# A change to a kernel

A Trainium2 kernel in Tile. Each change is traced through the code before it is run; then its result is given, and at the end why.

## The inputs

From the reference program:

~~~python
kernel_name = 'mk_adj_resnorm_d2_adj_1024_38a92d'
def setup_inputs(seed: int = 0):
    np.random.seed(seed)
    _w = jnp.asarray
    def _rec_inputs():
        import jax
        import jax.numpy as jnp
        _gk = jax.random.key(seed)
        x = -0.0003929 + 0.9999 * jax.random.normal(jax.random.fold_in(_gk, 1), (32, 512, 1024), jnp.float32)
        _w = (1.0 + jnp.arange(512, dtype=jnp.float32)) ** -0.5
        _w = _w / _w.mean()
        _pij = jnp.clip(0.0625 * _w[:, None] * _w[None, :], 0.0, 1.0)
        _a = jax.random.uniform(jax.random.fold_in(_gk, 2), (512, 512)) < _pij
        _a = jnp.logical_or(_a, jnp.swapaxes(_a, -1, -2))
        _a = jnp.logical_or(_a, jnp.eye(512, dtype=bool))
        _af = _a.astype(jnp.float32)
        _af = _af * jax.random.uniform(jax.random.fold_in(_gk, 3), (512, 512), jnp.float32, 0.05, 0.198159)
        adj = _af
        return x, adj
    x, adj = _rec_inputs()
    def _L0_gnn_setup():
        import jax, jax.numpy as jnp
        import numpy as np
        NEG_SLOPE = 0.01
        key = jax.random.key(seed)
        k1, k2, k3, k4, k5 = jax.random.split(key, 5)
        B, C, N, O = (32, 512, 1024, 512)
        x = jax.random.normal(k1, (B, C, N), dtype=jnp.float32)
        wq = jax.random.normal(k2, (C,), dtype=jnp.float32) * (1.0 / np.sqrt(C))
        wk = jax.random.normal(k3, (C,), dtype=jnp.float32) * (1.0 / np.sqrt(C))
        wm = jax.random.normal(k4, (O, C), dtype=jnp.float32) * (1.0 / np.sqrt(C))
        bm = jax.random.normal(k5, (O,), dtype=jnp.float32) * 0.01
        return {'x': x, 'wq': wq, 'wk': wk, 'wm': wm, 'bm': bm}
    _L0_gnn_all = _L0_gnn_setup()
    _L0_gnn_in = {k: v for k, v in _L0_gnn_all.items() if k in ('wq', 'wk', 'bm', )}
    del _L0_gnn_all
    def _L1_gnn_setup():
        import jax, jax.numpy as jnp
        import numpy as np
        DIM = 199
        K_HOP = 3
        def _khop_support(n, k):
            A = np.eye(n, dtype=np.float64)
            idx = np.arange(n)
            A[idx, (idx + 1) % n] = 1.0
            A[(idx + 1) % n, idx] = 1.0
            S = np.linalg.matrix_power(A, k)
            return (S > 0).astype(np.float32)
        key = jax.random.key(seed)
        kx, kk = jax.random.split(key)
        batch, n, f = (256, DIM, 1024)
        x = jax.random.normal(kx, (batch, n, f), dtype=jnp.float32)
        support = jnp.asarray(_khop_support(n, K_HOP))
        limit = float(np.sqrt(6.0 / (n + n)))
        kernel = jax.random.uniform(kk, (n, n), minval=-limit, maxval=limit, dtype=jnp.float32)
        bias = jnp.zeros((f,), dtype=jnp.float32)
        return {'x': x, 'support': support, 'kernel': kernel, 'bias': bias}
    _L1_gnn_all = _L1_gnn_setup()
    _L1_gnn_in = {k: v for k, v in _L1_gnn_all.items() if k in ('bias', )}
    del _L1_gnn_all
    return {
        "x": x,
        "adj": adj,
        "L0_gnn_wq": _L0_gnn_in["wq"],
        "L0_gnn_wk": _L0_gnn_in["wk"],
        "L0_gnn_bm": _L0_gnn_in["bm"],
        "L1_gnn_bias": _L1_gnn_in["bias"],
    }
~~~

## The kernel

This version passes the check below.

~~~python
from contextlib import ExitStack
import concourse.bass as bass
import concourse.tile as tile
from concourse import mybir
from concourse.masks import make_identity
from concourse._compat import with_exitstack
F32 = mybir.dt.float32
BF16 = mybir.dt.bfloat16
I8 = mybir.dt.int8
U32 = mybir.dt.uint32
AF = mybir.ActivationFunctionType
ALU = mybir.AluOpType
AX = mybir.AxisListType
NEG_SLOPE = 0.01
EPS = 1e-5
TINY = 2.0**-126
FAR = -1e30
@with_exitstack
def gat_gcn_resnorm_kernel(
    ctx: ExitStack,
    tc: tile.TileContext,
    x: bass.AP,
    adj: bass.AP,
    wq: bass.AP,
    wk: bass.AP,
    bm: bass.AP,
    bias: bass.AP,
    out: bass.AP,
):
    nc = tc.nc
    P = 128
    B, C, N = x.shape
    CT = C // P
    NT = N // P
    H = 512
    NH = N // H
    CE = C // 2 + 1
    ZW = C + 2
    G = P // 2
    RH = 60
    R = 2 * RH
    NB = N // R + 1
    LAST = N - (NB - 1) * R
    TL = 48
    NS = 2 * ((NB - 1) * RH + TL)
    const = ctx.enter_context(tc.tile_pool(name="const", bufs=1))
    xpool = ctx.enter_context(tc.tile_pool(name="xpool", bufs=12))
    tpool = ctx.enter_context(tc.tile_pool(name="tpool", bufs=2))
    ypool = ctx.enter_context(tc.tile_pool(name="ypool", bufs=4))
    vpool = ctx.enter_context(tc.tile_pool(name="vpool", bufs=4))
    junk = ctx.enter_context(tc.tile_pool(name="junk", bufs=1))
    small = ctx.enter_context(tc.tile_pool(name="small", bufs=3))
    ps_mm = ctx.enter_context(tc.tile_pool(name="ps_mm", bufs=3, space=bass.MemoryType.PSUM))
    ps_t = ctx.enter_context(tc.tile_pool(name="ps_t", bufs=1, space=bass.MemoryType.PSUM))
    dram = ctx.enter_context(tc.tile_pool(name="dram", bufs=1, space=bass.MemoryType.DRAM))
    ident = const.tile([P, P], F32, name="ident")
    make_identity(nc, ident)
    mhalf = const.tile([P, 1], F32, name="mhalf")
    nc.vector.memset(mhalf, -0.5)
    adj_sb = const.tile([P, CT, C], F32, name="adj_sb")
    nc.sync.dma_start(out=adj_sb, in_=adj.rearrange("(r p) c -> p r c", p=P))
    wq_sb = const.tile([P, CT], F32, name="wq_sb")
    nc.scalar.dma_start(out=wq_sb, in_=wq.rearrange("(t p) -> p t", p=P))
    wk_sb = const.tile([P, CT], F32, name="wk_sb")
    nc.scalar.dma_start(out=wk_sb, in_=wk.rearrange("(t p) -> p t", p=P))
    bm_sb = const.tile([P, CT], F32, name="bm_sb")
    nc.scalar.dma_start(out=bm_sb, in_=bm.rearrange("(t p) -> p t", p=P))
    bias_bc = const.tile([P, N], F32, name="bias_bc")
    nc.scalar.dma_start(out=bias_bc, in_=bias.partition_broadcast(P))
    tri = const.tile([P, 2, G], F32, name="tri")
    nc.vector.memset(tri, 1.0)
    for half in range(2):
        p0 = half * G
        nc.gpsimd.affine_select(
            out=tri[p0 : p0 + G, 0, :], in_=tri[p0 : p0 + G, 0, :], pattern=[[-2, G]],
            compare_op=ALU.is_ge, fill=0.0, base=half * RH, channel_multiplier=1,
        )
        nc.gpsimd.affine_select(
            out=tri[p0 : p0 + G, 1, :], in_=tri[p0 : p0 + G, 1, :], pattern=[[2, G]],
            compare_op=ALU.is_ge, fill=0.0, base=-2 - half * RH, channel_multiplier=-1,
        )
    nc.vector.memset(tri[:, :, 0:1], 1.0)
    for row, i in ((0, 0), (G, 1)):
        nc.vector.memset(tri[row : row + 1, i, :], 1.0)
        nc.vector.memset(tri[row : row + 1, 1 - i, :], 0.0)
    el = const.tile([P, 2], F32, name="el")
    nc.vector.memset(el[:, 0:1], 1.0)
    nc.vector.memset(el[:, 1:2], NEG_SLOPE)
    nc.vector.memset(el[0:1, :], 0.0)
    nc.vector.memset(el[G : G + 1, :], 0.0)
    nel = const.tile([P, 2], F32, name="nel")
    nc.vector.tensor_scalar(nel, el, -1.0, None, ALU.mult)
    first = const.tile([P, 2 * N - P], BF16, name="first")
    nc.vector.memset(first, TINY)
    nc.gpsimd.affine_select(
        out=first, in_=first, pattern=[[-1, 2 * N - P]], compare_op=ALU.is_ge,
        fill=0.0, base=N - P - 1, channel_multiplier=1,
    )
    zrow = const.tile([P, NT, ZW], F32, name="zrow")
    zs = const.tile([P, NB, ZW], F32, name="zs")
    nc.vector.memset(zs, 0.0)
    nc.vector.memset(zs[:, :, 0:1], FAR)
    nc.vector.memset(zs[:, :, C + 1 : ZW], 1.0)
    for row in (0, G):
        nc.vector.memset(zs[row : row + 1, :, C + 1 : ZW], 0.0)
    xs = {}
    def load(b, ct):
        xt = xpool.tile([P, N], F32, name=f"x_{b}_{ct}", tag="x")
        nc.sync.dma_start(out=xt, in_=x[b, ct * P : (ct + 1) * P, :])
        xs.setdefault(b, []).append(xt)
    for b in range(3):
        for ct in range(CT):
            load(b, ct)
    tdb = [dram.tile([3 * NS, ZW], F32, name=f"td{i}", tag=f"td{i}") for i in range(2)]
    for td in tdb:
        nc.sync.dma_start(
            out=td.rearrange("(s u) c -> s u c", u=3)[N:NS, 0, :], in_=zs[P + N - NS : P, 0, :]
        )
        odd = td.rearrange("(s w u) c -> s w (u c)", w=2, u=3)
        for r in range(0, NS // 2, P):
            n = min(P, NS // 2 - r)
            nc.sync.dma_start(
                out=odd[r : r + n, 1, ZW : 3 * ZW],
                in_=zs[0:n, 0:2, :].rearrange("p j c -> p (j c)"),
            )
    wmT = const.tile([P, CT, ZW], F32, name="wmT")
    for ct in range(CT):
        pt = ps_mm.tile([P, C], F32, name=f"pt_{ct}", tag="mm")
        for ot in range(CT):
            nc.tensor.transpose(
                pt[:, ot * P : (ot + 1) * P], adj_sb[:, ot, ct * P : (ct + 1) * P], ident
            )
        if ct % 2:
            nc.scalar.copy(wmT[:, ct, 1 : C + 1], pt)
        else:
            nc.vector.tensor_copy(wmT[:, ct, 1 : C + 1], pt)
    nc.vector.tensor_copy(wmT[:, :, 0], wq_sb)
    nc.vector.tensor_copy(wmT[:, :, C + 1], wk_sb)
    w1 = adj_sb
    nc.vector.tensor_tensor(w1, adj_sb, adj_sb, ALU.mult)
    for ct in range(CT):
        nc.vector.tensor_tensor(
            w1[:, ct, ct * P : (ct + 1) * P], w1[:, ct, ct * P : (ct + 1) * P], ident, ALU.add
        )
    lo, hi = slice(0, H), slice(H, N)
    nc.vector.tensor_tensor(bias_bc[:, hi], bias_bc[:, hi], bias_bc[:, lo], ALU.subtract)
    C2 = C // 2
    ws = const.tile([P, 3, CT // 2, C2], F32, name="ws")
    a11, a12 = w1[:, 0 : CT // 2, 0:C2], w1[:, CT // 2 : CT, 0:C2]
    a21, a22 = w1[:, 0 : CT // 2, C2:C], w1[:, CT // 2 : CT, C2:C]
    nc.vector.tensor_tensor(ws[:, 0], a21, a22, ALU.add)
    nc.vector.tensor_tensor(ws[:, 1], ws[:, 0], a11, ALU.subtract)
    nc.vector.tensor_tensor(ws[:, 2], a12, ws[:, 1], ALU.subtract)
    nc.vector.tensor_tensor(a21, a11, a21, ALU.subtract)
    quarters = {
        "A11": a11, "A12": a12, "A22": a22,
        "S1": ws[:, 0], "S2": ws[:, 1], "S3": a21, "S4": ws[:, 2],
    }
    lq = const.tile([P, 2 * NB * G], F32, name="lq")
    lw = lq.rearrange("p (k g) -> p k g", g=G)
    rows = const.tile([P, NT, 3 * ZW], F32, name="rows")
    room = {
        ("T1", 0): (5, 2), ("T2", 0): (5, 0), ("T2", 1): (5, 1),
        ("T1", 1): (6, 0), ("T3", 1): (6, 2), ("T3", 0): (6, 1),
        ("T4", 0): (7, 0), ("T4", 1): (7, 2),
    }
    info = {}
    ys = {}
    vs = {}
    ranks = {}
    due = {}
    us = {}
    ops = {}
    zps = {}
    tabs = {}
    tds = {}
    mixes = {}
    bws = {}
    qbs = {}
    tops = {}
    def project(b, nt, part):
        xb = xs[b]
        if part == 0:
            zps[b, nt] = ps_mm.tile([P, 2, H], F32, name=f"zp_{b}_{nt}", tag="mm")
        zp = zps[b, nt]
        for ct in range(part * CT // 2, (part + 1) * CT // 2):
            for h in range(2):
                nc.tensor.matmul(
                    zp[:, h, 0:CE],
                    xb[ct][:, nt * P : (nt + 1) * P],
                    wmT[:, ct, h * CE : (h + 1) * CE],
                    start=(ct == 0),
                    stop=(ct == CT - 1),
                )
        if part == 1:
            nc.scalar.copy(
                zrow[:, nt, :].rearrange("p (h c) -> p h c", h=2), zps.pop((b, nt))[:, :, 0:CE]
            )
    def peak(b):
        tops[b] = small.tile([P, 1], F32, name=f"q8_{b}", tag="q8")
        nc.vector.tensor_reduce(tops[b], zrow[:, :, 0], AX.X, ALU.max)
    def spread(b, to="lq"):
        pool, tag = (ps_mm, "mm") if to == "v" else (ps_t, "t")
        qb = pool.tile([P, N], F32, name=f"qb_{b}", tag=tag)
        for nt in range(NT):
            nc.tensor.transpose(
                qb[:, nt * P : (nt + 1) * P], zrow[:, nt, 0:1].to_broadcast([P, P]), ident
            )
        mx = ps_mm.tile([P, N], F32, name=f"mx_{b}", tag="mm")
        nc.tensor.transpose(mx[:, 0:P], tops.pop(b).to_broadcast([P, P]), ident)
        qmax = small.tile([P, 1], F32, name=f"qmax_{b}", tag="qmax")
        bw = small.tile([P, 2], F32, name=f"bw_{b}", tag="bw")
        nc.vector.tensor_reduce(qmax, mx[:, 0:P], AX.X, ALU.max)
        nc.vector.tensor_scalar(bw, nel, qmax, None, ALU.mult)
        if to == "v":
            qs = vpool.tile([P, N], F32, name=f"qs_{b}", tag="v")
            nc.scalar.copy(qs, qb)
            qb = qs
        elif to == "lq":
            qs = lq[:, 0:N]
            nc.scalar.copy(qs, qb)
        else:
            qs = qb
        kc = small.tile([P, NT], F32, name=f"kc_{b}", tag="kc")
        nc.vector.tensor_copy(kc, zrow[:, :, C + 1])
        nc.vector.memset(zrow[:, :, C + 1], 1.0)
        td = tdb[b % 2]
        rank = small.tile([P, NT], F32, name=f"rank_{b}", tag="rank")
        ranki = small.tile([P, NT], U32, name=f"ranki_{b}", tag="ranki")
        sgn = small.tile([P, NT], F32, name=f"sgn_{b}", tag="sgn")
        ranks[b] = (rank, ranki)
        tds[b] = td
        bws[b] = bw
        info[b] = (qs, kc, sgn, qmax)
        qbs[b] = qb
    def place(b, nt):
        rank, ranki = ranks[b]
        qs = qbs[b]
        o = N - P - nt * P
        lt = junk.tile([P, N], I8, name=f"lt_{b}_{nt}", tag="lt")
        nc.vector.scalar_tensor_tensor(
            lt, qs, zrow[:, nt, 0:1], first[:, o : o + N],
            ALU.subtract, ALU.is_lt, accum_out=rank[:, nt : nt + 1],
        )
        nc.vector.tensor_scalar(ranki[:, nt : nt + 1], rank[:, nt : nt + 1], 3.0, None, ALU.mult)
    def send(b, nt):
        td, ranki = tds[b], ranks[b][1]
        sc = nc.gpsimd.indirect_dma_start(
            out=td[:, :],
            out_offset=bass.IndirectOffsetOnAxis(ap=ranki[:, nt : nt + 1], axis=0),
            in_=zrow[:, nt, :],
            in_offset=None,
            bounds_check=3 * N - 3,
            oob_is_err=False,
        )
        tc.declare_no_dep(sc.ins, group=f"sc_{b}", reason="ranks are distinct")
        tc.add_to_no_dep_group(f"sc_{b}", sc.ins)
    def order(b, nt):
        place(b, nt)
        send(b, nt)
    def count(b, nt):
        qs, kc, sgn, qmax = info[b]
        sg = junk.tile([P, N], I8, name=f"sg_{b}_{nt}", tag="sg")
        nc.scalar.activation(
            sg, qs, AF.Sign, bias=kc[:, nt : nt + 1], accum_out=sgn[:, nt : nt + 1]
        )
    def share(b):
        qs, kc, sgn, qmax = info[b]
        half = small.tile([P, NT], U32, name=f"half_{b}", tag="half")
        nc.vector.tensor_scalar(half, sgn, -0.25, 0.25 * N - 0.25, ALU.mult, ALU.add)
        idx = small.tile([P, NT], U32, name=f"idx_{b}", tag="idx")
        nc.vector.tensor_scalar(idx, half, 2.0, None, ALU.mult)
        t = small.tile([P, 2, NT], F32, name=f"tk_{b}", tag="tk")
        nc.vector.tensor_scalar(t[:, 0, :], kc, qmax, 0.0, ALU.add, ALU.min)
        nc.vector.tensor_scalar(t[:, 1, :], kc, qmax, 0.0, ALU.add, ALU.max)
        tl = small.tile([P, NT], F32, name=f"tl_{b}", tag="tl")
        nc.vector.scalar_tensor_tensor(tl, t[:, 0, :], NEG_SLOPE, t[:, 1, :], ALU.mult, ALU.add)
        ac = small.tile([P, NT, 3], F32, name=f"ac_{b}", tag="ac")
        nc.scalar.activation(ac[:, :, 1], t[:, 0, :], AF.Exp, scale=1.0 - NEG_SLOPE)
        nc.scalar.activation(ac[:, :, 2], t[:, 1, :], AF.Exp, scale=NEG_SLOPE - 1.0)
        info[b] = (idx, ac, kc, tl)
    def fetch(b):
        zd = tds[b].rearrange("(s u) c -> s u c", u=3)
        full = zd[0 : (NB - 1) * R, 0, :].rearrange("(j q p) c -> q p j c", q=2, p=RH)
        for half in range(2):
            r = (NB - 1) * R + half * RH
            n = min(RH, N - r)
            nc.sync.dma_start(
                out=zs[half * G + 1 : half * G + 1 + n, NB - 1, :], in_=zd[r : r + n, 0, :]
            )
        for j0, j1 in ((0, 2), (NB - 2, NB - 1), (2, NB - 2)):
            for half in range(2):
                nc.sync.dma_start(
                    out=zs[half * G + 1 : half * G + 1 + RH, j0:j1, :],
                    in_=full[half, :, j0:j1, :],
                )
    def weigh(b, part):
        bw = bws[b]
        if part == 0:
            w = small.tile([P, 2, NB], F32, name=f"w_{b}", tag="w")
            tabs[b] = w
        w = tabs[b]
        some = ((NB - 2, NB), (0, 2)) if part == 0 else ((0, NB - 2), (2, NB))
        for i, (j0, j1) in enumerate(some):
            nc.scalar.activation(
                w[:, i, j0:j1], zs[:, j0:j1, 0], AF.Exp,
                bias=bw[:, i : i + 1], scale=el[:, i : i + 1],
            )
        for i, (j0, j1) in enumerate(some):
            if part == 1:
                j0, j1 = max(j0, 1), min(j1, NB - 1)
            k = j0 - 1 if i == 0 else NB - 1 + j0
            nc.vector.tensor_tensor(
                lw[:, k : k + j1 - j0],
                tri[:, i, :].unsqueeze(1).to_broadcast([P, j1 - j0, G]),
                w[:, i, j0:j1].unsqueeze(2).to_broadcast([P, j1 - j0, G]),
                ALU.mult,
            )
        if part == 1:
            ends = w.rearrange("p i j -> p (i j)")[:, 0 : 2 * NB : 2 * NB - 1]
            nc.vector.tensor_tensor(
                lw[:, 2 * NB - 2 :], tri, ends.unsqueeze(2).to_broadcast([P, 2, G]), ALU.mult
            )
    def table(b, step, by=nc.gpsimd, pool=ps_t):
        td = tds[b].rearrange("(s w u) c -> s w u c", w=2, u=3)
        tp = pool.tile([P, 2, H], F32, name=f"tp_{b}_{step}", tag="t" if pool is ps_t else "mm")
        js = (NB - 1 - step, step)
        ks = (js[0] - 1 if js[0] else 2 * NB - 2, 2 * NB - 1 if js[1] == NB - 1 else NB - 1 + js[1])
        for h in range(2):
            for i, j in enumerate(js):
                nc.tensor.matmul(
                    tp[i * G : (i + 1) * G, h, 0:CE], lw[:, ks[i], :],
                    zs[:, j, h * CE : (h + 1) * CE], start=True, stop=True,
                )
        ts = tpool.tile([P, ZW], F32, name=f"ts_{b}_{step}", tag="ts")
        nc.scalar.copy(ts.rearrange("p (h c) -> p h c", h=2), tp[:, :, 0:CE])
        for i, j in enumerate(js):
            to = j - 1 + 2 * i
            if 0 <= to < NB and i == 0:
                by.tensor_copy(zs[0:1, to, 1:ZW], ts[0:1, 1:ZW])
            elif 0 <= to < NB:
                nc.scalar.copy(zs[G : G + 1, to, 1:ZW], ts[G : G + 1, 1:ZW])
        for i, j in enumerate(js):
            n = RH if j < NB - 1 else TL
            nc.sync.dma_start(
                out=td[j * RH : j * RH + n, 0, 1 + i, :], in_=ts[i * G + 1 : i * G + 1 + n, :]
            )
    def pick(b, mt):
        idx = info[b][0]
        nc.gpsimd.indirect_dma_start(
            out=rows[:, mt, :],
            out_offset=None,
            in_=tds[b].rearrange("(s u) c -> s (u c)", u=3),
            in_offset=bass.IndirectOffsetOnAxis(ap=idx[:, mt : mt + 1], axis=0),
            bounds_check=N,
            oob_is_err=False,
        )
    def own(b, k0=0, k1=NT):
        idx, ac, kc, tl = info[b]
        if k0 == 0:
            g = rows.rearrange("p k (u c) -> p k u c", u=3)
            ra = small.tile([P, NT, 3], F32, name=f"ra_{b}", tag="ra")
            mixes[b] = (g, ra)
        g, ra = mixes[b]
        n, ks = k1 - k0, slice(k0, k1)
        t = small.tile([P, NT], F32, name=f"s_{b}_{k0}", tag="s")[:, 0:n]
        nc.vector.tensor_tensor(t, g[:, ks, 0, 0], kc[:, ks], ALU.add)
        nc.vector.scalar_tensor_tensor(t, t, NEG_SLOPE, t, ALU.mult, ALU.max)
        nc.vector.tensor_tensor(t, t, tl[:, ks], ALU.subtract)
        nc.scalar.activation(ac[:, ks, 0], t, AF.Exp)
    def norm(b, k0=0, k1=NT):
        idx, ac, kc, tl = info[b]
        g, ra = mixes[b]
        n, ks = k1 - k0, slice(k0, k1)
        den = small.tile([P, NT], F32, name=f"den_{b}_{k0}", tag="den")[:, 0:n]
        nc.vector.tensor_tensor(ra[:, ks], g[:, ks, :, C + 1], ac[:, ks], ALU.mult)
        nc.vector.tensor_reduce(den, ra[:, ks], AX.X, ALU.add)
        nc.vector.reciprocal(den, den)
        nc.vector.tensor_tensor(
            ra[:, ks], ac[:, ks], den.unsqueeze(2).to_broadcast([P, n, 3]), ALU.mult
        )
    def shares(b, k0=0, k1=NT):
        own(b, k0, k1)
        norm(b, k0, k1)
    def scale(b, some):
        g, ra = mixes[b]
        for k in some:
            u = g[:, k, 1, 1 : C + 1]
            nc.scalar.activation(u, u, AF.Copy, scale=ra[:, k, 1:2])
    def gain(b, some):
        g, ra = mixes[b]
        for k in some:
            u = g[:, k, 1, 1 : C + 1]
            for i in (2, 0):
                nc.vector.scalar_tensor_tensor(
                    u, g[:, k, i, 1 : C + 1], ra[:, k, i : i + 1], u, ALU.mult, ALU.add
                )
            us.setdefault(b, []).append(u)
    def stats(key, t):
        who = "_".join(str(i) for i in key)
        st = small.tile([P, NH, 6], F32, name=f"st_{who}", tag="st")
        for h in range(NH):
            nc.vector.bn_stats(st[:, h, :], t[:, h * H : (h + 1) * H])
        mv = small.tile([P, 2], F32, name=f"mv_{who}", tag="mv")
        nc.vector.bn_aggr(mv, st)
        due[key] = [t, mv]
    def root(*key):
        mv = due[key][1]
        rs = small.tile([P, 1], F32, name="rs_" + "_".join(str(i) for i in key), tag="rs")
        nc.gpsimd.tensor_scalar(rs, mv[:, 1:2], EPS, None, ALU.add)
        nc.gpsimd.tensor_tensor(rs, rs, mhalf, ALU.pow)
        due[key].append(rs)
    def shift(*key):
        t, mv, rs = due[key]
        nb = small.tile([P, 1], F32, name="nb_" + "_".join(str(i) for i in key), tag="nb")
        nc.vector.scalar_tensor_tensor(nb, mv[:, 0:1], -1.0, rs, ALU.mult, ALU.mult)
        due[key].append(nb)
    def apply(*key, by=None):
        t, mv, rs, nb = due.pop(key)
        if by is None:
            nc.scalar.activation(t, t, AF.Identity, bias=nb, scale=rs)
        else:
            by.tensor_scalar(t, t, rs, nb, ALU.mult, ALU.add)
    def turn(b, ot):
        ub = us[b]
        op = ps_mm.tile([P, N], F32, name=f"op_{b}_{ot}", tag="mm")
        for mt in range(NT):
            nc.tensor.transpose(
                op[:, mt * P : (mt + 1) * P], ub[mt][:, ot * P : (ot + 1) * P], ident
            )
        t = ypool.tile([P, N], F32, name=f"y_{b}_{ot}", tag="y")
        nc.scalar.activation(t, op, AF.Relu, bias=bm_sb[:, ot : ot + 1])
        ys.setdefault(b, []).append(t)
    def join(b, ot):
        if ot > 0:
            shift(0, b, ot - 1)
        t = ys[b][ot]
        nc.vector.tensor_tensor(t, t, xs[b][ot], ALU.add)
        stats((0, b, ot), t)
        if ot > 0:
            apply(0, b, ot - 1)
    def sums(b, *some):
        yt = ys[b]
        for name, a in some:
            k, u = room[name, a]
            t = rows[:, k, u * ZW : u * ZW + H]
            t1, t2 = [rows[:, k, u * ZW : u * ZW + H] for k, u in (room["T1", a], room["T2", a])]
            y1, y2 = yt[a], yt[CT // 2 + a]
            of, less = {
                "T1": (y1[:, hi], y1[:, lo]), "T2": (y2[:, hi], t1),
                "T3": (y2[:, hi], y1[:, hi]), "T4": (y2[:, lo], t2),
            }[name]
            (nc.gpsimd if a and name != "T1" else nc.vector).tensor_tensor(t, of, less, ALU.subtract)
    def layer1(b):
        yt = ys[b]
        def part(name, a):
            if name[0] == "Y":
                return yt[(CT // 2) * (name[1] == "2") + a][:, lo if name[2] == "1" else hi]
            k, u = room[name, a]
            return rows[:, k, u * ZW : u * ZW + H]
        def make(w, y, m):
            if m == 0 or b == B - 1:
                ops[b, w] = ps_mm.tile([P, 2, H], F32, name=f"o{w}_{b}_{m}", tag="mm")
            for a in range(CT // 2):
                nc.tensor.matmul(
                    ops[b, w][:, m, :], quarters[w][:, a, m * P : (m + 1) * P], part(y, a),
                    start=(a == 0), stop=(a == CT // 2 - 1),
                )
        def read(mt, half, w, m, *of):
            if (b, mt) not in vs:
                vs[b, mt] = vpool.tile([P, N], F32, name=f"v_{b}_{mt}", tag="v")
            x0 = ops[b, w][:, m, :] if w else vs[b, mt][:, half]
            x1 = bias_bc[:, half] if not of else vs[b, of[0]][:, of[1]]
            nc.vector.tensor_tensor(vs[b, mt][:, half], x0, x1, ALU.add)
        mul, get = [], {}
        for w, y in (
            ("A11", "Y11"), ("S1", "T1"), ("S2", "T2"), ("S3", "T3"),
            ("S4", "Y22"), ("A22", "T4"), ("A12", "Y21"),
        ):
            for m in range(2):
                mul.append(lambda w=w, y=y, m=m: make(w, y, m))
        for m in range(2):
            u, v = m, 2 + m
            for name, what in (
                ("c1", (u, lo, "A11", m)),
                ("c5", (v, hi, "S1", m)),
                ("u2", (u, hi, "S2", m, u, lo)),
                ("u3", (v, lo, "S3", m, u, hi)),
                ("u4", (u, hi, None, m, v, hi)),
                ("12", (u, hi, "S4", m, u, hi)),
                ("22", (v, hi, None, m, v, lo)),
                ("21", (v, lo, "A22", m, v, lo)),
                ("11", (u, lo, "A12", m, u, lo)),
            ):
                get[name, m] = lambda what=what: read(*what)
        def reads(*names):
            for name in names:
                for m in range(2):
                    get[name, m]()
        return mul, get, reads
    def stats1(b, mt):
        stats((1, b, mt), vs[b, mt])
        root(1, b, mt)
    def store(b, mt):
        nc.sync.dma_start(out=out[b, mt * P : (mt + 1) * P, :], in_=vs.pop((b, mt)))
    def rest(b, after):
        mul, get, reads = layer1(b)
        names = (("c1",), ("c5",), ("u2",), ("u3", "u4"), ("12", "22"), ("21",), ("11",))
        sums(b, ("T1", 0), ("T1", 1), ("T2", 0), ("T3", 0), ("T4", 0))
        for i in range(len(mul)):
            mul[i]()
            if i == 3:
                sums(b, ("T2", 1), ("T3", 1), ("T4", 1))
            for name in names[i // 2]:
                if b == B - 1:
                    get[name, i % 2]()
                elif i % 2:
                    reads(name)
            after(i)
    def last(b, late):
        halves = []
        def after(i):
            mt = 1
            if i == 0:
                late(b - 1)
            if i == 11:
                for mt in (2, 3):
                    stats1(b, mt)
                mt = 1
                st = small.tile([P, NH, 6], F32, name=f"st_1_{b}_{mt}", tag="st")
                nc.vector.bn_stats(st[:, 1, :], vs[b, mt][:, hi])
                halves.append(st)
                for mt in (2, 3):
                    shift(1, b, mt)
                    apply(1, b, mt)
                    store(b, mt)
            if i == 12:
                stats1(b, 0)
                shift(1, b, 0)
                apply(1, b, 0)
                store(b, 0)
        rest(b, after)
        t, st = vs[b, 1], halves[0]
        nc.vector.bn_stats(st[:, 0, :], t[:, lo])
        mv = small.tile([P, 2], F32, name=f"mv_1_{b}_1", tag="mv")
        nc.vector.bn_aggr(mv, st)
        due[1, b, 1] = [t, mv]
        root(1, b, 1)
        shift(1, b, 1)
        t, mv, rs, nb = due.pop((1, b, 1))
        nc.scalar.activation(t[:, lo], t[:, lo], AF.Identity, bias=nb, scale=rs)
        nc.vector.tensor_scalar(t[:, hi], t[:, hi], rs, nb, ALU.mult, ALU.add)
        for some in (lo, hi):
            nc.sync.dma_start(out=out[b, P : 2 * P, some], in_=t[:, some])
    def phase(s, mid, new, step=None, done=0):
        mul, get, reads = layer1(s)
        def rank(*some):
            for nt in some:
                if nt >= done:
                    place(new, nt)
                    if not done:
                        count(new, nt)
                if nt < 3:
                    send(new, nt)
        if step is not None:
            table(mid, step, pool=ps_mm)
        mul[0]()
        mul[1]()
        sums(s, ("T2", 1), ("T3", 1), ("T4", 1))
        rank(0, 1, 2)
        mul[2]()
        mul[3]()
        get["c1", 0]()
        rank(3)
        get["c1", 1]()
        rank(4, 5)
        for mt in range(5):
            pick(mid, mt)
        reads("c5")
        mul[4]()
        mul[5]()
        pick(mid, 5)
        rank(6)
        get["u2", 0]()
        rank(7)
        get["u2", 1]()
        send(new, 3)
        send(new, 4)
        mul[6]()
        mul[7]()
        pick(mid, 6)
        for nt in range(5, NT):
            send(new, nt)
        reads("u3", "u4")
        mul[8]()
        mul[9]()
        reads("12", "22")
        mul[10]()
        mul[11]()
        pick(mid, 7)
        fetch(new)
        reads("21")
        mul[12]()
        mul[13]()
        shares(mid, 0, NT // 2)
        scale(mid, range(NT // 2))
        reads("11")
        gain(mid, range(NT // 2))
    def begin():
        for z in range(NT):
            project(0, z, 0)
            project(0, z, 1)
        peak(0)
        spread(0, "v")
        for nt in range(NT):
            order(0, nt)
        fetch(0)
        for z in range(NT):
            if z == NT - 2:
                weigh(0, 0)
            if z == NT - 1:
                weigh(0, 1)
            project(1, z, 0)
            if z == NT - 1:
                table(0, 0)
            project(1, z, 1)
            count(0, z)
        table(0, 1)
        share(0)
        peak(1)
        spread(1, "v")
        for z in range(NT):
            step = 2 * z + 2
            for nt in range(2 * z, 2 * z + 2):
                if nt < NT:
                    place(1, nt)
            project(2, z, 0)
            if step < NB:
                table(0, step)
            if z < NT // 2:
                send(1, 2 * z)
            project(2, z, 1)
            if step + 1 < NB:
                table(0, step + 1)
            if z < NT // 2:
                send(1, 2 * z + 1)
            if z == NT // 2 - 1:
                fetch(1)
            if z >= NT // 2 - 1:
                for nt in range(2 * z - 6, min(2 * z - 4, NT)):
                    count(1, nt)
            if z == NT - 4:
                weigh(1, 0)
            if z == NT - 3:
                table(1, 0)
                for mt in range(NT):
                    pick(0, mt)
                weigh(1, 1)
            if z == NT - 2:
                table(1, 1, nc.vector)
        table(1, 2, nc.vector)
        peak(2)
        spread(2, "ps")
    def opening():
        for nt in range(NT // 2):
            place(2, nt)
            table(1, 3 + nt, pool=ps_mm)
        share(1)
        shares(0, 0, NT // 2)
        scale(0, range(NT // 2))
        count(2, 0)
        table(1, 7, pool=ps_mm)
        count(2, 1)
        gain(0, range(NT // 2))
        shares(0, NT // 2, NT)
        scale(0, range(NT // 2, NT))
        table(1, 8, pool=ps_mm)
        gain(0, range(NT // 2, NT))
        for nt in range(2, NT):
            count(2, nt)
        for ot in range(CT):
            turn(0, ot)
            join(0, ot)
            root(0, 0, ot)
            load(3, ot)
        shift(0, 0, CT - 1)
        apply(0, 0, CT - 1)
        sums(0, ("T1", 0), ("T1", 1), ("T2", 0), ("T3", 0), ("T4", 0))
        phase(0, 1, 2, done=NT // 2)
    def slot(s):
        new, mid, old = s + 2, s + 1, s - 1
        tz = NT // 2
        for z in range(NT):
            step, ot = 2 * (z - tz), z - tz
            if z == NT - 1:
                turn(s, CT - 1)
                sums(s, ("T1", 0), ("T1", 1))
            project(new, z, 0)
            if step >= 0:
                table(mid, step)
            if z == NT - 1:
                join(s, CT - 1)
                root(0, s, CT - 1)
            if 0 <= ot < CT - 1:
                turn(s, ot)
            project(new, z, 1)
            if z == 0:
                shares(s, NT // 2, NT)
                scale(s, (4, 5))
                gain(s, (4, 5))
            if z == 1:
                scale(s, (6, 7))
                gain(s, (6,))
            if z == 2:
                weigh(mid, 0)
                gain(s, (7,))
            if z == 3:
                for mt in (0, 1):
                    stats1(old, mt)
            if step == 0:
                weigh(mid, 1)
            if step >= 0:
                table(mid, step + 1, pool=ps_mm if z == NT - 1 else ps_t)
            if step == 4:
                share(mid)
            if 0 <= ot < CT - 1:
                join(s, ot)
                root(0, s, ot)
            if ot == 0:
                for mt in (0, 1):
                    shift(1, old, mt)
                    apply(1, old, mt, by=nc.vector)
                    store(old, mt)
            if ot == 1:
                for mt in (2, 3):
                    stats1(old, mt)
            if ot == 2:
                for mt in (2, 3):
                    shift(1, old, mt)
            if new + 1 < B and z >= tz:
                load(new + 1, ot)
        peak(new)
        shift(0, s, CT - 1)
        sums(s, ("T2", 0), ("T3", 0), ("T4", 0))
        spread(new)
        apply(0, s, CT - 1)
        for mt in (2, 3):
            apply(1, old, mt)
            store(old, mt)
        phase(s, mid, new, NB - 1)
    def end():
        s, mid, old = B - 2, B - 1, B - 3
        shares(s, NT // 2, NT)
        scale(s, range(NT // 2, NT))
        gain(s, range(NT // 2, NT))
        weigh(mid, 0)
        for ot in range(CT):
            turn(s, ot)
            table(mid, ot)
            if ot == 1:
                weigh(mid, 1)
            join(s, ot)
            root(0, s, ot)
            if ot == 1:
                for mt in (0, 1):
                    stats1(old, mt)
            if ot == 2:
                for mt in (0, 1):
                    shift(1, old, mt)
                    apply(1, old, mt, by=nc.vector)
                    store(old, mt)
        shift(0, s, CT - 1)
        apply(0, s, CT - 1)
        def late(b):
            for mt in (2, 3):
                stats1(b, mt)
            for mt in (2, 3):
                shift(1, b, mt)
                apply(1, b, mt, by=nc.vector)
                store(b, mt)
        def after(i):
            if CT + i < NB:
                table(mid, CT + i)
            if i == 0:
                late(old)
                share(mid)
            if i == 5:
                for mt in range(6):
                    pick(mid, mt)
            if i in (7, 11):
                pick(mid, 6 + (i - 7) // 4)
        rest(s, after)
        shares(mid, 0, NT // 2)
        scale(mid, range(NT // 2))
        gain(mid, (0, 1))
        own(mid, NT // 2, NT)
        gain(mid, (2, 3))
        norm(mid, NT // 2, NT)
        scale(mid, range(NT // 2, NT))
        gain(mid, range(NT // 2, NT))
        for ot in range(CT):
            turn(mid, ot)
            join(mid, ot)
            root(0, mid, ot)
            if ot == 1:
                for mt in (0, 1):
                    stats1(s, mt)
            if ot == 2:
                for mt in (0, 1):
                    shift(1, s, mt)
                    apply(1, s, mt, by=nc.vector)
                    store(s, mt)
        shift(0, mid, CT - 1)
        apply(0, mid, CT - 1)
        last(mid, late)
    with tc.manual_schedule():
        begin()
        opening()
        for s in range(1, B - 2):
            slot(s)
        end()
_INS = ["x", "adj", "L0_gnn_wq", "L0_gnn_wk", "L0_gnn_bm", "L1_gnn_bias"]
_OUTS = [((32, 512, 1024), "float32")]
def kernel(**inputs):
    import numpy as _np
    import concourse.bacc as _bacc
    import concourse.tile as _tile
    from concourse import mybir as _mybir
    from concourse.bass_utils import run_bass_kernel_spmd as _run
    nc = _bacc.Bacc("TRN2", target_bir_lowering=False, num_devices=1)
    arrays, args = {}, []
    for name in _INS:
        a = _np.ascontiguousarray(inputs[name])
        arrays[f"in_{name}_dram"] = a
        args.append(nc.dram_tensor(f"in_{name}_dram", a.shape, _mybir.dt.from_np(a.dtype), kind="ExternalInput").ap())
    for i, (shape, dtype) in enumerate(_OUTS):
        dt = _mybir.dt.from_np(_np.dtype(dtype))
        args.append(nc.dram_tensor(f"out_{i}_dram", shape, dt, kind="ExternalOutput").ap())
    with _tile.TileContext(nc) as tc:
        gat_gcn_resnorm_kernel(tc, *args)
    r = _run(nc, [arrays], core_ids=[0])
    got = tuple(r.results[0][f"out_{i}_dram"] for i in range(len(_OUTS)))
    return got[0]
~~~

## The check

Each version is built for the chip and then run in the instruction-level simulator with its race detector on. The run must end, and the outputs must be finite and agree with the reference within bounds. A version can fail by a data race, a semaphore race, a deadlock, NaN or inf, wrong values, a read of memory that it has not written, or a refusal by the build. The simulator fills memory that was never written with NaN and refuses most reads of bytes that still belong to an earlier tile. Tile gives a tile its slot at its first write; tiles of one tag take their slots in the order in which the code first writes them, while other ready work may be reordered; a deadlock over slots is found when the kernel is built. The race detector takes semaphore waits and drains, with what follows from them, as order. Queue order serves between TensorE's matmuls and transposes, except in the row-tile case below; on another engine it does not order a compute instruction's write after an earlier compute instruction's read, whatever the distance. It also counts as data races, when nothing orders them, two engines on one PSUM bank and 32-partition quadrant, reads included; two matmuls from different row tiles of one tiling mode into one bank and quadrant; and two Pool instructions in which different Q7 cores both read or both write the same 16 partitions, the cores being counted from each operand's start partition. A wait on an engine's compute instruction covers its earlier compute instructions. Most reads of SBUF or PSUM bytes last written under another tensor's name are refused, padding included.

## Change 1, to the kernel above

~~~diff
--- before.py
+++ after.py
@@ -199,6 +199,10 @@
     def peak(b):
         tops[b] = small.tile([P, 1], F32, name=f"q8_{b}", tag="q8")
         nc.vector.tensor_reduce(tops[b], zrow[:, :, 0], AX.X, ALU.max)
+        kc = small.tile([P, NT], F32, name=f"kc_{b}", tag="kc")
+        nc.vector.tensor_copy(kc, zrow[:, :, C + 1])
+        nc.vector.memset(zrow[:, :, C + 1], 1.0)
+        info[b] = kc
     def spread(b, to="lq"):
         pool, tag = (ps_mm, "mm") if to == "v" else (ps_t, "t")
         qb = pool.tile([P, N], F32, name=f"qb_{b}", tag=tag)
@@ -216,14 +220,9 @@
             qs = vpool.tile([P, N], F32, name=f"qs_{b}", tag="v")
             nc.scalar.copy(qs, qb)
             qb = qs
-        elif to == "lq":
+        else:
             qs = lq[:, 0:N]
             nc.scalar.copy(qs, qb)
-        else:
-            qs = qb
-        kc = small.tile([P, NT], F32, name=f"kc_{b}", tag="kc")
-        nc.vector.tensor_copy(kc, zrow[:, :, C + 1])
-        nc.vector.memset(zrow[:, :, C + 1], 1.0)
         td = tdb[b % 2]
         rank = small.tile([P, NT], F32, name=f"rank_{b}", tag="rank")
         ranki = small.tile([P, NT], U32, name=f"ranki_{b}", tag="ranki")
@@ -231,7 +230,7 @@
         ranks[b] = (rank, ranki)
         tds[b] = td
         bws[b] = bw
-        info[b] = (qs, kc, sgn, qmax)
+        info[b] = (qs, info[b], sgn, qmax)
         qbs[b] = qb
     def place(b, nt):
         rank, ranki = ranks[b]
@@ -459,7 +458,7 @@
             k, u = room[name, a]
             return rows[:, k, u * ZW : u * ZW + H]
         def make(w, y, m):
-            if m == 0 or b == B - 1:
+            if m == 0 or b == B - 1 and w in ("S4", "A12"):
                 ops[b, w] = ps_mm.tile([P, 2, H], F32, name=f"o{w}_{b}_{m}", tag="mm")
             for a in range(CT // 2):
                 nc.tensor.matmul(
@@ -475,7 +474,7 @@
         mul, get = [], {}
         for w, y in (
             ("A11", "Y11"), ("S1", "T1"), ("S2", "T2"), ("S3", "T3"),
-            ("S4", "Y22"), ("A22", "T4"), ("A12", "Y21"),
+            ("A22", "T4"), ("S4", "Y22"), ("A12", "Y21"),
         ):
             for m in range(2):
                 mul.append(lambda w=w, y=y, m=m: make(w, y, m))
@@ -487,9 +486,9 @@
                 ("u2", (u, hi, "S2", m, u, lo)),
                 ("u3", (v, lo, "S3", m, u, hi)),
                 ("u4", (u, hi, None, m, v, hi)),
-                ("12", (u, hi, "S4", m, u, hi)),
                 ("22", (v, hi, None, m, v, lo)),
                 ("21", (v, lo, "A22", m, v, lo)),
+                ("12", (u, hi, "S4", m, u, hi)),
                 ("11", (u, lo, "A12", m, u, lo)),
             ):
                 get[name, m] = lambda what=what: read(*what)
@@ -498,114 +497,124 @@
                 for m in range(2):
                     get[name, m]()
         return mul, get, reads
-    def stats1(b, mt):
-        stats((1, b, mt), vs[b, mt])
-        root(1, b, mt)
+    def stats1(b, *some):
+        for mt in some:
+            stats((1, b, mt), vs[b, mt])
+    def roots(b, *some):
+        for mt in some:
+            root(1, b, mt)
+    def ready(b, *some):
+        for mt in some:
+            shift(1, b, mt)
+        for mt in some:
+            apply(1, b, mt)
+            store(b, mt)
     def store(b, mt):
         nc.sync.dma_start(out=out[b, mt * P : (mt + 1) * P, :], in_=vs.pop((b, mt)))
     def rest(b, after):
         mul, get, reads = layer1(b)
-        names = (("c1",), ("c5",), ("u2",), ("u3", "u4"), ("12", "22"), ("21",), ("11",))
-        sums(b, ("T1", 0), ("T1", 1), ("T2", 0), ("T3", 0), ("T4", 0))
+        names = (("c1",), ("c5",), ("u2",), ("u3", "u4", "22"), ("21",), ("12",), ("11",))
         for i in range(len(mul)):
             mul[i]()
-            if i == 3:
-                sums(b, ("T2", 1), ("T3", 1), ("T4", 1))
+            if i == 1:
+                sums(b, ("T2", 0), ("T2", 1), ("T3", 1), ("T3", 0), ("T4", 1), ("T4", 0))
             for name in names[i // 2]:
-                if b == B - 1:
+                if b == B - 1 and i > 9:
                     get[name, i % 2]()
                 elif i % 2:
                     reads(name)
             after(i)
-    def last(b, late):
-        halves = []
+    def last(b):
+        parts = {}
+        def half(mt, h):
+            st = parts.setdefault(mt, small.tile([P, NH, 6], F32, name=f"st_1_{b}_{mt}", tag="st"))
+            nc.vector.bn_stats(st[:, h, :], vs[b, mt][:, h * H : (h + 1) * H])
+        def whole(mt):
+            t = vs[b, mt]
+            mv = small.tile([P, 2], F32, name=f"mv_1_{b}_{mt}", tag="mv")
+            nc.vector.bn_aggr(mv, parts[mt])
+            due[1, b, mt] = [t, mv]
+            root(1, b, mt)
+            shift(1, b, mt)
+            t, mv, rs, nb = due.pop((1, b, mt))
+            nc.scalar.activation(t[:, lo], t[:, lo], AF.Identity, bias=nb, scale=rs)
+            nc.vector.tensor_scalar(t[:, hi], t[:, hi], rs, nb, ALU.mult, ALU.add)
+            for some in (lo, hi):
+                nc.sync.dma_start(out=out[b, mt * P : (mt + 1) * P, some], in_=t[:, some])
         def after(i):
-            mt = 1
-            if i == 0:
-                late(b - 1)
+            if i == 1:
+                for some in ((0, 1), (2, 3)):
+                    stats1(b - 1, *some)
+                    roots(b - 1, *some)
+                    ready(b - 1, *some)
+            if i == 9:
+                stats1(b, 2, 3)
+                roots(b, 2, 3)
+            if i == 10:
+                half(0, 1)
             if i == 11:
-                for mt in (2, 3):
-                    stats1(b, mt)
-                mt = 1
-                st = small.tile([P, NH, 6], F32, name=f"st_1_{b}_{mt}", tag="st")
-                nc.vector.bn_stats(st[:, 1, :], vs[b, mt][:, hi])
-                halves.append(st)
-                for mt in (2, 3):
-                    shift(1, b, mt)
-                    apply(1, b, mt)
-                    store(b, mt)
-            if i == 12:
-                stats1(b, 0)
-                shift(1, b, 0)
-                apply(1, b, 0)
-                store(b, 0)
+                half(1, 1)
+                ready(b, 2, 3)
+            if i in (12, 13):
+                half(i - 12, 0)
+                whole(i - 12)
         rest(b, after)
-        t, st = vs[b, 1], halves[0]
-        nc.vector.bn_stats(st[:, 0, :], t[:, lo])
-        mv = small.tile([P, 2], F32, name=f"mv_1_{b}_1", tag="mv")
-        nc.vector.bn_aggr(mv, st)
-        due[1, b, 1] = [t, mv]
-        root(1, b, 1)
-        shift(1, b, 1)
-        t, mv, rs, nb = due.pop((1, b, 1))
-        nc.scalar.activation(t[:, lo], t[:, lo], AF.Identity, bias=nb, scale=rs)
-        nc.vector.tensor_scalar(t[:, hi], t[:, hi], rs, nb, ALU.mult, ALU.add)
-        for some in (lo, hi):
-            nc.sync.dma_start(out=out[b, P : 2 * P, some], in_=t[:, some])
-    def phase(s, mid, new, step=None, done=0):
+    def phase(s, mid, new):
         mul, get, reads = layer1(s)
         def rank(*some):
             for nt in some:
-                if nt >= done:
-                    place(new, nt)
-                    if not done:
-                        count(new, nt)
-                if nt < 3:
-                    send(new, nt)
-        if step is not None:
-            table(mid, step, pool=ps_mm)
+                place(new, nt)
+                count(new, nt)
         mul[0]()
         mul[1]()
-        sums(s, ("T2", 1), ("T3", 1), ("T4", 1))
-        rank(0, 1, 2)
+        rank(0, 1)
+        sums(s, ("T2", 0), ("T2", 1), ("T3", 1))
+        pick(mid, 0)
+        pick(mid, 1)
         mul[2]()
         mul[3]()
+        rank(2)
+        sums(s, ("T3", 0), ("T4", 1))
         get["c1", 0]()
+        for nt in range(3):
+            send(new, nt)
+            pick(mid, nt + 2)
         rank(3)
         get["c1", 1]()
-        rank(4, 5)
-        for mt in range(5):
-            pick(mid, mt)
-        reads("c5")
+        sums(s, ("T4", 0))
         mul[4]()
         mul[5]()
+        rank(4, 5)
         pick(mid, 5)
+        send(new, 3)
+        reads("c5")
+        mul[6]()
+        mul[7]()
         rank(6)
+        pick(mid, 6)
+        send(new, 4)
+        send(new, 5)
         get["u2", 0]()
         rank(7)
         get["u2", 1]()
-        send(new, 3)
-        send(new, 4)
-        mul[6]()
-        mul[7]()
-        pick(mid, 6)
-        for nt in range(5, NT):
-            send(new, nt)
-        reads("u3", "u4")
         mul[8]()
         mul[9]()
-        reads("12", "22")
+        pick(mid, 7)
+        send(new, 6)
+        send(new, 7)
+        fetch(new)
+        reads("u3", "u4", "22")
         mul[10]()
         mul[11]()
-        pick(mid, 7)
-        fetch(new)
         reads("21")
         mul[12]()
         mul[13]()
         shares(mid, 0, NT // 2)
         scale(mid, range(NT // 2))
+        reads("12")
+        gain(mid, (0, 1))
         reads("11")
-        gain(mid, range(NT // 2))
+        gain(mid, (2, 3))
     def begin():
         for z in range(NT):
             project(0, z, 0)
@@ -645,48 +654,41 @@
             if z < NT // 2:
                 send(1, 2 * z + 1)
             if z == NT // 2 - 1:
+                for mt in range(NT):
+                    pick(0, mt)
                 fetch(1)
             if z >= NT // 2 - 1:
                 for nt in range(2 * z - 6, min(2 * z - 4, NT)):
                     count(1, nt)
-            if z == NT - 4:
-                weigh(1, 0)
-            if z == NT - 3:
-                table(1, 0)
-                for mt in range(NT):
-                    pick(0, mt)
-                weigh(1, 1)
-            if z == NT - 2:
-                table(1, 1, nc.vector)
-        table(1, 2, nc.vector)
+        share(1)
         peak(2)
-        spread(2, "ps")
     def opening():
-        for nt in range(NT // 2):
-            place(2, nt)
-            table(1, 3 + nt, pool=ps_mm)
-        share(1)
         shares(0, 0, NT // 2)
         scale(0, range(NT // 2))
-        count(2, 0)
-        table(1, 7, pool=ps_mm)
-        count(2, 1)
         gain(0, range(NT // 2))
+        weigh(1, 0)
+        table(1, 0)
         shares(0, NT // 2, NT)
         scale(0, range(NT // 2, NT))
-        table(1, 8, pool=ps_mm)
-        gain(0, range(NT // 2, NT))
-        for nt in range(2, NT):
-            count(2, nt)
+        table(1, 1)
+        gain(0, (4, 5))
+        weigh(1, 1)
+        table(1, 2)
+        gain(0, (6, 7))
         for ot in range(CT):
             turn(0, ot)
+            if ot == CT - 1:
+                sums(0, ("T1", 0), ("T1", 1))
+            table(1, 3 + ot)
             join(0, ot)
             root(0, 0, ot)
             load(3, ot)
+        table(1, NB - 2, pool=ps_mm)
+        spread(2)
+        table(1, NB - 1, pool=ps_mm)
         shift(0, 0, CT - 1)
         apply(0, 0, CT - 1)
-        sums(0, ("T1", 0), ("T1", 1), ("T2", 0), ("T3", 0), ("T4", 0))
-        phase(0, 1, 2, done=NT // 2)
+        phase(0, 1, 2)
     def slot(s):
         new, mid, old = s + 2, s + 1, s - 1
         tz = NT // 2
@@ -698,9 +700,14 @@
             project(new, z, 0)
             if step >= 0:
                 table(mid, step)
+            if ot == 0:
+                roots(old, 0, 1)
+            if ot > 0:
+                root(0, s, ot - 1)
+            if ot == 2:
+                roots(old, 2, 3)
             if z == NT - 1:
                 join(s, CT - 1)
-                root(0, s, CT - 1)
             if 0 <= ot < CT - 1:
                 turn(s, ot)
             project(new, z, 1)
@@ -715,8 +722,7 @@
                 weigh(mid, 0)
                 gain(s, (7,))
             if z == 3:
-                for mt in (0, 1):
-                    stats1(old, mt)
+                stats1(old, 0, 1)
             if step == 0:
                 weigh(mid, 1)
             if step >= 0:
@@ -725,94 +731,84 @@
                 share(mid)
             if 0 <= ot < CT - 1:
                 join(s, ot)
-                root(0, s, ot)
             if ot == 0:
                 for mt in (0, 1):
                     shift(1, old, mt)
                     apply(1, old, mt, by=nc.vector)
                     store(old, mt)
             if ot == 1:
-                for mt in (2, 3):
-                    stats1(old, mt)
+                stats1(old, 2, 3)
             if ot == 2:
                 for mt in (2, 3):
                     shift(1, old, mt)
             if new + 1 < B and z >= tz:
                 load(new + 1, ot)
+        root(0, s, CT - 1)
         peak(new)
+        spread(new)
+        table(mid, NB - 1, pool=ps_mm)
         shift(0, s, CT - 1)
-        sums(s, ("T2", 0), ("T3", 0), ("T4", 0))
-        spread(new)
         apply(0, s, CT - 1)
         for mt in (2, 3):
             apply(1, old, mt)
             store(old, mt)
-        phase(s, mid, new, NB - 1)
+        phase(s, mid, new)
     def end():
         s, mid, old = B - 2, B - 1, B - 3
         shares(s, NT // 2, NT)
         scale(s, range(NT // 2, NT))
-        gain(s, range(NT // 2, NT))
+        gain(s, (4, 5))
         weigh(mid, 0)
+        table(mid, 0)
+        gain(s, (6,))
+        table(mid, 1)
+        gain(s, (7,))
+        weigh(mid, 1)
         for ot in range(CT):
             turn(s, ot)
-            table(mid, ot)
-            if ot == 1:
-                weigh(mid, 1)
+            if ot == CT - 1:
+                sums(s, ("T1", 0), ("T1", 1))
+            table(mid, 2 + ot)
             join(s, ot)
             root(0, s, ot)
-            if ot == 1:
-                for mt in (0, 1):
-                    stats1(old, mt)
-            if ot == 2:
-                for mt in (0, 1):
-                    shift(1, old, mt)
-                    apply(1, old, mt, by=nc.vector)
-                    store(old, mt)
         shift(0, s, CT - 1)
         apply(0, s, CT - 1)
-        def late(b):
-            for mt in (2, 3):
-                stats1(b, mt)
-            for mt in (2, 3):
-                shift(1, b, mt)
-                apply(1, b, mt, by=nc.vector)
-                store(b, mt)
+        share(mid)
         def after(i):
-            if CT + i < NB:
-                table(mid, CT + i)
-            if i == 0:
-                late(old)
-                share(mid)
+            if i == 1:
+                table(mid, CT + 2)
+                stats1(old, 0, 1)
+                roots(old, 0, 1)
+                ready(old, 0, 1)
+            if i == 2:
+                table(mid, CT + 3)
+                stats1(old, 2, 3)
+                roots(old, 2, 3)
+                ready(old, 2, 3)
+            if i == 4:
+                table(mid, CT + 4)
             if i == 5:
                 for mt in range(6):
                     pick(mid, mt)
-            if i in (7, 11):
-                pick(mid, 6 + (i - 7) // 4)
+            if i in (7, 9):
+                pick(mid, 6 + (i - 7) // 2)
+            if i == 11:
+                shares(mid, 0, NT // 2)
+                scale(mid, range(NT // 2))
+                gain(mid, range(NT // 2))
         rest(s, after)
-        shares(mid, 0, NT // 2)
-        scale(mid, range(NT // 2))
-        gain(mid, (0, 1))
-        own(mid, NT // 2, NT)
-        gain(mid, (2, 3))
-        norm(mid, NT // 2, NT)
+        shares(mid, NT // 2, NT)
         scale(mid, range(NT // 2, NT))
         gain(mid, range(NT // 2, NT))
         for ot in range(CT):
             turn(mid, ot)
+            if ot == CT - 1:
+                sums(mid, ("T1", 0), ("T1", 1))
             join(mid, ot)
             root(0, mid, ot)
-            if ot == 1:
-                for mt in (0, 1):
-                    stats1(s, mt)
-            if ot == 2:
-                for mt in (0, 1):
-                    shift(1, s, mt)
-                    apply(1, s, mt, by=nc.vector)
-                    store(s, mt)
         shift(0, mid, CT - 1)
         apply(0, mid, CT - 1)
-        last(mid, late)
+        last(mid)
     with tc.manual_schedule():
         begin()
         opening()
~~~

### Trace

1. Hunks in order.
 - `peak`: takes over `kc`, tag "kc" (3 slots), and the memset of `zrow[:, :, C + 1]`.
 - `spread`: `qs` goes to `vpool` or to `lq[:, 0:N]`; the "ps" form goes.
 - `make`: in the last batch only "S4" and "A12" get a PSUM tile per `m`.
 - Product order: A22 before S4; reads "22" and "21" before "12".
 - `stats1`/`roots`/`ready`: split helpers over tags st, mv, rs, nb.
 - `rest`: new read table, sums at i == 1.
 - `last`: stores of batch b-1 at i == 1, tail in halves.
 - `phase`: picks, sends and sums interleaved differently.
 - `begin`/`opening`: picks of batch 0 earlier, batch 1's weigh and tables later.
 - `slot`: roots moved, last table before `phase`.
 - `end`: the work on `old` leaves the `ot` loop for `after`.

2. `peak`/`spread`. Does the memset destroy a key before it is read? `nc.vector.tensor_copy(kc, zrow[:, :, C + 1])` precedes it, and the transposes in `spread` read column 0 only. At the end of `begin`, kc_0, kc_1 and kc_2 are live, filling 3 slots. `info[1]` is a full tuple when `share(1)` runs, since `spread(1, "v")` came earlier. Closed.

3. `spread(new)` now precedes `table(mid, NB - 1, pool=ps_mm)`. Does the copy into `lq[:, 0:N]` destroy weights that table still needs? NB = 9 and G = 64, so lq has 1152 columns and the copy covers k = 0..15. Step 8 has js = (0, 8), so ks = (16, 17), columns 1024 to 1151. They are disjoint. Step 7 uses lower blocks and is issued before the copy.

4. Weights in `opening` and `end`. Part 0 makes k = 6, 7 and 8, 9. Step 0 uses ks (7, 8), step 1 uses (6, 9). Step 2 follows `weigh(..., 1)`. In `end` the steps are 0, 1, then 2..5, then 6, 7, 8 at i = 1, 2, 4; the picks come at i = 5. All nine tables precede them.

5. `begin`: `pick(0, mt)` at z == 3. Table steps run 2,3 / 4,5 / 6,7 / 8 for z = 0..3, and step 8 is issued earlier in the same trip. `share(0)` is earlier too. Closed by `if step < NB`.

6. Rows reused by the T quarters: T1(0), T2 in block 5; T1(1), T3 in 6; T4 in 7. In `phase`, pick 5 follows mul[5] and both T4 sums, which read T2. Pick 6 follows mul[7]. Pick 7 follows mul[9], now A22 with T4. In `end` picks come at i = 5, 7, 9, matching. T1 at ot == 3 reads yt[0], yt[1], applied by joins 1 and 2.

7. Read order. "22" needs (v, lo) before "21" adds A22, and "u4" needs (v, hi) before "22" changes it. The list "u3", "u4", "22", then "21", keeps both. "12" only adds S4 to (u, hi). In `last`, i = 9 completes batches 2 and 3, i = 10 and 11 the hi halves, 12 and 13 the lo halves. Values hold.

8. Small tags in `slot`. At z = 3, mv of old 0, 1; at z = 4, a third from `join(s, 0)`, then old 0, 1 released. At z = 5, mv of (s,1) and old 2, 3 make three. At z = 6, roots for (s,1), old 2, 3 fill rs with three; `apply(0, s, 1)` frees one before `root(0, s, 2)`. After the loop H joins old 2, 3: three. Each allocation follows the release it needs.

9. `parts.setdefault(mt, small.tile(...))` evaluates the tile call on the second half too, making a tile never written. As a slot comes only at first write, it takes none. How the builder treats the repeated name is not printed.

10. Now `vpool`, `bufs=4`, tag "v". Who holds the slots on entering `end`? The last `slot` has s = B-3 = 29; its `phase` writes vs[29, 0..3], in order 0, 1, 2, 3, four tiles for four slots. Batch 28 was stored in that slot. qs_0 and qs_1 are long finished. So all four slots belong to batch 29.

11. In `end`, old = 29 and s = 30. The removed lines did `stats1(old, mt)`, `apply`, `store(old, mt)` for mt 0, 1 inside the `ot` loop, before `rest`. Is there any new release before `rest(s, after)`? The `ot` loop has `turn`, `sums`, `table`, `join`, `root` only; none touches vs. So at `rest` no slot is free.

12. `rest(30)` by hand. i = 0: `mul[0]()`, no read as `i % 2` is 0; `after(0)` matches no branch. i = 1: `mul[1]()`, six sums, then `reads("c1")`. That calls read(0, lo, "A11", 0), which makes vs[30, 0] and writes it with `nc.vector.tensor_tensor(vs[b, mt][:, half], x0, x1, ALU.add)`. This first write needs a slot. Only afterwards does `after(1)` run `stats1(old, 0, 1)`, `roots`, `ready`, whose `store(old, 0)` would release vs[29, 0].

13. Could the later work run ahead? `bn_stats` of vs[29, 0] is also on VectorE, placed behind the blocked write. The body sits in `with tc.manual_schedule():`, which by its name keeps the written order per engine; its code is not printed. With that order, the write waits for a release that needs `bn_stats`, `shift` and `apply`, and `bn_stats` waits behind the write. The Trainium skill's PSUM page says that the VectorE queue is strict FIFO, so the chip would not break the cycle. Only a scheduler free to move ready work across could.

14. The prior order had two slots free before c1, and `late(old)` at i = 0 before c5 at i = 3. The new one is short by two slots at c1. `last` repeats it: no store of batch 30 occurs in its `ot` loop, c1 of batch 31 is read at i = 1, and `after(1)` then handles `b - 1`. So there are two independent places.

15. PSUM in `rest` and `last`: at most three "mm" tiles live, with each product read before the third next one; S4 and A12 per `m` are read at once. No other blockage.

16. Weighing. Dataflow, values and row reuse hold. The one fault is the slot cycle on tag "v", met first at vs[30, 0] in `end`, again in `last`. Under kept order it is certain and found at build. The doubt is whether ready work may pass the blocked write. The forecast is a deadlock.

Verdict before the run: it deadlocks (chance of passing: 27 in 100).

### Result

The version deadlocked.

~~~text
DeadlockException: Deadlock detected!
Tile v_30_0_18198 (needed by I-18199, InstTensorTensor from kernel.py::473) is waiting for a slot of tag 'v' of pool 'vpool' (bufs=4); all of that tag's slots are held by v_29_0_17837, v_29_1_17862, v_29_2_17886, v_29_3_17888.
If the tiles on a line above must be live at the same time, raise bufs= for their tag or give some of them another tag.
  line 835, in kernel: with _tile.TileContext(nc) as tc:
~~~

## Trying a fix

Steps 12 to 14 found it: v_30_0 is the first write of read "c1" at i = 1, and v_29_0 to v_29_3 hold all 4 slots. The release must come before that read, so the branches of `end` and `last` move to i = 0.

~~~diff
--- before.py
+++ after.py
@@ -543,5 +543,5 @@
                 nc.sync.dma_start(out=out[b, mt * P : (mt + 1) * P, some], in_=t[:, some])
         def after(i):
-            if i == 1:
+            if i == 0:
                 for some in ((0, 1), (2, 3)):
                     stats1(b - 1, *some)
@@ -776,5 +776,5 @@
         share(mid)
         def after(i):
-            if i == 1:
+            if i == 0:
                 table(mid, CT + 2)
                 stats1(old, 0, 1)
~~~

In `end`, tiles 0 and 1 of batch 29 are stored before "c1" and tiles 2 and 3 at i = 2, before "c5" at i = 3. In `last`, all four of batch 30 are stored at i = 0. Each pair holds two of three mv, rs and nb slots. Table step 6 also moves, still after step 5. What remains is the never-written st tile of `half` and anything in the tail that the deadlock hid. Chance of passing: 82 in 100.

The patched version passed the check.

The run confirms that moving both branches to i = 0 ends the slot cycle, and the check found no second fault in the tail; nothing ran on a chip. The patch cures the fault. It gives up coding the statistics and stores, and table step 6, behind product 1, the T sums and "c1". In `last` "c1" needs only tiles 0 and 1 stored first; no run tested that hunk alone.

## Why change 1 failed

The rule follows from the stated slot behaviour and the message: where the written order is kept per engine, a first write that finds all slots held needs a release that is not coded behind it on the same engine, and `rest` codes the reads of trip i ahead of `after(i)`. Before the change the store at `ot == 2` and `late(old)` at i = 0 kept to that order. The message shows that the builder did not move the release ahead.

On a chip. The build stops while the instructions are being ordered, so no program exists and nothing reaches a chip.

The trace in hindsight. The forecast was right. Step 12 decided it: c1 is read before `after(1)`.

Slips off the path: step 3, "`spread(new)` now precedes" the table: in `slot` it already did, since `phase` began with that table, and `spread(2, "ps")` also came before `table(1, 8, pool=ps_mm)`; new is only that batch 2's spread now copies into `lq`. Step 7, "completes batches 2 and 3": these are tiles vs[31, 2] and vs[31, 3]. Step 8, "H joins old 2, 3": the third rs is that of `root(0, s, CT - 1)`.

Step 13 rested on the unprinted `manual_schedule`; the message settles that the blocked write was not passed. Step 9's repeated tile call stays in the patched version, so the check accepts it there. Step 14's second place, `last`, was never reported by a message, since the build stopped in `end`; the patched version mends it as well. The `ot` loop that step 14 gives to `last` is the second one of `end`, ahead of the call.

To carry over. When a change moves the last use or store of old tiles later, list per tag who holds each slot at the next first write, and check in the exact call order (reads before `after(i)` here) that enough releases are coded ahead of it.
